# A change to a kernel

A Trainium2 kernel in raw Bass. Each change is traced through the code before it is run; then its result is given, and at the end why.

## The inputs

From the reference program:

~~~python
kernel_name = 'mk_sandwich_d1_jaxref_r4_3cd17d'
~~~

The reference program's inputs, by name, type and shape:

~~~text
L0_attn_x: float32 [4, 2048, 256]
L0_attn_qkv_w: float32 [768, 256]
L0_attn_proj_w: float32 [256, 256]
L0_attn_proj_b: float32 [256]
L0_attn_curvature: float32 [1, 4, 1, 1]
L0_ffn_ln_gamma: float32 [256]
L0_ffn_ln_beta: float32 [256]
L0_ffn_mu: float32 [256, 16, 16]
L0_ffn_scale: float32 [1]
L0_ffn_w1: float32 [16, 256, 64]
L0_ffn_b1: float32 [16, 64]
L0_ffn_w2: float32 [16, 64, 256]
L0_ffn_b2: float32 [16, 256]
~~~

## The kernel

This version passes the check below. Parts that the changes do not touch are left out, as marked.

~~~python
from contextlib import ExitStack
import concourse.bass as bass
from concourse import mybir
F32 = mybir.dt.float32
BF16 = mybir.dt.bfloat16
ALU = mybir.AluOpType
ACT = mybir.ActivationFunctionType
AX_X = mybir.AxisListType.X
B, T, C = 4, 2048, 256
P = 128
NT = T // P
H, HD = 16, 16
G = 4
NG = H // G
N_STD, N_COS, N_HYP = 6, 6, 4
E, S, HID = 16, 16, 64
SLOTS = E * S
KROWS = 6 * HD + 6
PW = HD + 1
HW3 = 3 * PW
# ... lines 21 to 42 left out
def stack_rows():
    rows, row = [], 0
    for n in (3, 2, 1):
        rows += [("k", HD * row, 0, HD * n), ("k", 6 * HD + row, 3 * HD, n)]
        rows += [("q", HD * to, HD * (3 - n), HD) for to in range(row, row + n)]
        rows.append(("q", 6 * HD + row, 3 * HD + 3 - n, n))
# ... lines 49 to 130 left out
U = 4
BANKED = ("chunk", "rows", "spread", "untranspose", "take")
def build_constants(nc, ctx, d):
    def sb(name, shape, dt=F32):
        return ctx.enter_context(nc.sbuf_tensor("k_" + name, shape, dt))
# ... lines 136 to 150 left out
def build_places(nc, ctx, k):
    def sb(name):
        return ctx.enter_context(nc.sbuf_tensor("k_" + name, [P, G, T], BF16))
    def sem(name):
        return ctx.enter_context(nc.semaphore(name))
    return dict(k, KS=[sb(f"KS{i}") for i in range(2)], QS=[sb(f"QS{i}") for i in range(2)],
                stack_loaded=[sem(f"stack_loaded{i}") for i in range(NG)],
                v_stored=[sem(f"v_stored{i}") for i in range(2)],
                parts_stored=[sem(f"parts_stored{i}") for i in range(2)])
# ... lines 160 to 184 left out
                                 compare_op=ALU.is_ge, fill=-BIG, base=0, channel_multiplier=-1))
            made(g.affine_select(out=k["pos_upb"][:, :], in_=k["zero"][:, :], pattern=[[1, P]],
                                 compare_op=ALU.is_ge, fill=BIG, base=0, channel_multiplier=-1))
            made(g.affine_select(out=k["neg_lowb"][:, :], in_=k["zero"][:, :], pattern=[[-1, P]],
                                 compare_op=ALU.is_ge, fill=-BIG, base=0, channel_multiplier=1))
            made(g.tensor_copy(k["identb"][:, :], k["ident"][:, :]))
        @block.vector
        def _(dve):
            dve.wait_ge(curv_loaded, 16)
            nc.vector.reciprocal(k["inv_c"][:, :], k["curv"][:, :]).then_inc(inv_made, 1)
        @block.scalar
        def _(act):
            act.wait_ge(inv_made, 1)
            nc.scalar.activation(k["root"][:, :], k["inv_c"][:, :], ACT.Sqrt)
PARTS = 64
def load_stack_rows(sp, k, d, b, g, at, i):
    side, to, row, rows = STACK_ROWS[i]
    part = d["parts_h"][b, "qk".index(side), G * g:G * g + G, :, :]
    if side == "k" or rows == HD:
        src = part[:, row:row + rows, :].rearrange("h r t -> r h t")
    else:
        src = part[:, row, :].partition_broadcast(rows)
    sp.dma_start(k["KS" if side == "k" else "QS"][at][to:to + rows, :, :], src).then_inc(k["stack_loaded"][at], 16)
NGRP = B * NT // U
FAC = 11
def block_project(nc, k, d):
    ctx = ExitStack()
    with ctx:
        def sb(name, shape, dt=F32):
            return ctx.enter_context(nc.sbuf_tensor("a_" + name, shape, dt))
        def ps(name, dt=F32):
            return ctx.enter_context(nc.psum_tensor("a_" + name, [P, 2048 // (4 if dt == F32 else 2)], dt))
        def sem(name):
            return ctx.enter_context(nc.semaphore("a_" + name))
        w = sb("w", [P, 2, 3 * C])
        cos = sb("cos", [P, NT, 8])
        sin = sb("sin", [P, NT, 8])
        X = sb("X", [P, 3, U, C])
        xn = sb("xn", [P, U, C])
        xT = sb("xT", [P, U, 2, P])
        T1 = sb("T1", [P, U, 64, 8])
        T2 = sb("T2", [P, U, 64, 8])
        QK = sb("QK", [P, 2, U, 2 * C])
        SQ = sb("SQ", [P, 2 * U, 10 * HD])
        V = sb("V", [P, 2, NG, U, G, PW])
        F = sb("F", [P, U, 2, H])
        N2 = sb("N2", [P, 2 * U, 10])
        RN = sb("RN", [P, U, 2, N_COS])
        HN = sb("HN", [P, U, 2, N_HYP])
        HT = sb("HT", [P, U, 2, N_HYP])
        AU = sb("AU", [P, U, 2, N_HYP])
        AR = sb("AR", [P, U, 2, N_HYP])
        AP3 = sb("AP3", [P, U, 2 * N_HYP, 3], BF16)
# ... lines 238 to 245 stand in the diff
        v_bank = [ps(f"v{i}") for i in range(2)]
        tq_bank, tk_bank = ps("tq", BF16), ps("tk", BF16)
        w_loaded, filled = sem("w_loaded"), sem("filled")
        x_loaded = [sem(f"x_loaded{i}") for i in range(3)]
        bs_done, var_ready, std_ready, rstd_ready = map(sem, ["bs_done", "var_ready", "std_ready", "rstd_ready"])
        xn_ready, xt_psum, xt_ready, qkv_done, rot_done, qk_ready, v_ready = map(
            sem, ["xn_ready", "xt_psum", "xt_ready", "qkv_done", "rot_done", "qk_ready", "v_ready"])
        sq_done, roots_ready, fac_step = map(sem, ["sq_done", "roots_ready", "fac_step"])
        sc_done, hi_done, r_done, mid_done, lo_done, aug_done, tq_done, tk_done, evq_done, evk_done = map(
            sem, ["sc_done", "hi_done", "r_done", "mid_done", "lo_done", "aug_done", "tq_done", "tk_done",
                  "evq_done", "evk_done"])
        v_stored, parts_stored = k["v_stored"], k["parts_stored"]
        FILLED = 5 + N_HYP
        def group_of(i):
            return i // U, i % U
        with nc.Block() as block:
            @block.sync
            def _(sp):
                def load_x(m):
                    b, j = divmod(m, NT // U)
                    sp.dma_start(X[:, m % 3, :, :], d["x"][b, j * QT:(j + 1) * QT, :].rearrange(
                        "(n p) c -> p n c", p=P)).then_inc(x_loaded[m % 3], 16)
                load_x(0)
                sp.dma_start(w[:, :, :], d["wqkv"].rearrange("(k p) n -> p k n", p=P)).then_inc(w_loaded, 16)
                sp.dma_start(cos[:, :, :], d["cos"].rearrange("(n p) f -> p n f", p=P)).then_inc(w_loaded, 16)
                sp.dma_start(sin[:, :, :], d["sin"].rearrange("(n p) f -> p n f", p=P)).then_inc(w_loaded, 16)
# ... lines 272 to 278 stand in the diff
                    if m < NGRP:
                        b, j = divmod(m, NT // U)
                        sp.wait_ge(v_ready, (m + 1) * U)
# ... lines 282 to 300 stand in the diff
                for g, i in early:
                    load_stack_rows(sp, k, d, 0, g, (COS_G, HYP_G).index(g) ^ 1, i)
                for i in range(2):
                    sp.wait_ge(v_stored[i], (NGRP // 2) * 16)
            @block.gpsimd
# ... lines 306 to 314 stand in the diff
                pool.wait_ge(filled, 5)
                for h in range(N_HYP):
                    g.tensor_scalar(F[:, :, 1, 12 + h], F[:, :, 1, 12 + h], k["curv"][:, h:h + 1], -1.0,
                                    ALU.mult, ALU.mult).then_inc(filled, 1)
                pool.wait_ge(filled, FILLED)
                def rotate(i):
                    m, u = group_of(i)
                    pool.wait_ge(rot_done, i + 1)
                    if i >= 2 * U:
                        pool.wait_ge(sc_done, i - 2 * U + 1)
                    qk = QK[:, m % 2, u, :].rearrange("p (a s f) -> p a s f", s=2, f=8)
                    t1 = T1[:, u, :, :].rearrange("p (a s) f -> p a s f", s=2)
                    t2 = T2[:, u, :, :].rearrange("p (a s) f -> p a s f", s=2)
                    g.tensor_tensor(qk[:, :, 0, :], t1[:, :, 0, :], t2[:, :, 1, :], ALU.add)
# ... lines 329 to 346 stand in the diff
                        rotate(now)
                    if m:
                        added(m - 1)
                    if m < NGRP:
                        rotate(now + 1)
                    if m:
                        rest(old)
                        rest(old + 1)
                    if m < NGRP:
                        rotate(now + 2)
                    if m:
                        rest(old + 2)
                        rest(old + 3)
                    if m < NGRP:
                        rotate(now + 3)
            @block.vector
            def _(dve):
                v = nc.vector
                dve.wait_ge(w_loaded, 16 * 3)
                dve.wait_ge(filled, FILLED)
                def variance(m):
                    x, s = stats[m % 2], st[m % 2]
                    dve.wait_ge(x_loaded[m % 3], (m // 3 + 1) * 16)
                    for u in range(U):
                        v.bn_stats(x[:, u, :], X[:, m % 3, u, :]).then_inc(bs_done, 1)
                    dve.wait_ge(bs_done, (m + 1) * U)
                    if m >= 2:
                        dve.wait_ge(xn_ready, (m - 1) * U)
                    pick = x[:, :, :].rearrange("p n s -> p s n")
                    v.tensor_tensor(s[:, 0, :], pick[:, 1, :], pick[:, 4, :], ALU.add).then_inc(var_ready, 1)
                    v.tensor_tensor(s[:, 1, :], pick[:, 1, :], pick[:, 4, :], ALU.subtract).then_inc(var_ready, 1)
                    v.tensor_tensor(s[:, 2, :], pick[:, 2, :], pick[:, 5, :], ALU.add).then_inc(var_ready, 1)
                    dve.wait_ge(var_ready, m * VAR + 3)
                    v.tensor_tensor(s[:, 4, :], s[:, 1, :], s[:, 1, :], ALU.mult).then_inc(var_ready, 1)
                    dve.wait_ge(var_ready, m * VAR + 4)
                    v.scalar_tensor_tensor(out=s[:, 3, :], in0=s[:, 4, :], scalar=C / 4.0, in1=s[:, 2, :],
                                           op0=ALU.mult, op1=ALU.add).then_inc(var_ready, 1)
                def normal(m):
                    s = st[m % 2]
                    dve.wait_ge(std_ready, m + 1)
                    v.reciprocal(s[:, 5, :], s[:, 4, :]).then_inc(rstd_ready, 1)
                    dve.wait_ge(rstd_ready, m * 2 + 1)
                    v.scalar_tensor_tensor(out=s[:, 0, :], in0=s[:, 0, :], scalar=-0.5, in1=s[:, 5, :], op0=ALU.mult,
                                           op1=ALU.mult).then_inc(rstd_ready, 1)
                def rotate(i):
                    m, u = group_of(i)
                    n = i % NT
                    dve.wait_ge(qkv_done, i + 1)
                    if i >= U:
                        dve.wait_ge(qk_ready, i - U + 1)
                    src = qk_bank[i % 2][:, :].rearrange("p (a f) -> p a f", f=8)
                    v.tensor_tensor(T1[:, u, :, :], src, cos[:, n:n + 1, :].to_broadcast([P, 64, 8]), ALU.mult)
# ... lines 399 to 405 stand in the diff
                    v.tensor_tensor(HN[:, :, :, :].rearrange("p n q h -> p (n q) h"), N2[:, :, 6:10],
                                    k["inv_c"][:, :].unsqueeze(1).to_broadcast([P, 2 * U, N_HYP]),
                                    ALU.add).then_inc(fac_step, 1)
                def factors(m):
                    n = m * FAC
                    dve.wait_ge(roots_ready, m + 1)
                    v.tensor_scalar(RN[:, :, :, :], RN[:, :, :, :], 1e-12, None, ALU.max).then_inc(fac_step, 1)
                    v.tensor_copy(AU[:, :, 0, :], HT[:, :, 0, :]).then_inc(fac_step, 1)
                    v.tensor_tensor(AU[:, :, 1, :], HT[:, :, 1, :],
                                    k["curv"][:, :].unsqueeze(1).to_broadcast([P, U, N_HYP]),
                                    ALU.mult).then_inc(fac_step, 1)
                    dve.wait_ge(fac_step, n + 3)
                    v.reciprocal(F[:, :, :, 6:12], RN[:, :, :, :]).then_inc(fac_step, 1)
                    aug = AU[:, :, :, :].rearrange("p n q h -> p n (q h)")
                    left = AR[:, :, :, :].rearrange("p n q h -> p n (q h)")
                    dve.wait_ge(fac_step, n + 5)
                    if m:
                        dve.wait_ge(aug_done, 2 * m)
                    v.tensor_copy(AP3[:, :, :, 0], aug).then_inc(fac_step, 1)
                    dve.wait_ge(fac_step, n + 6)
                    v.tensor_scalar(F[:, :, 0, 6:12], F[:, :, 0, 6:12], HD ** 0.5, None, ALU.mult).then_inc(fac_step, 1)
                    dve.wait_ge(fac_step, n + 7)
                    v.tensor_tensor(left, aug, AP3[:, :, :, 0], ALU.subtract).then_inc(fac_step, 1)
                    dve.wait_ge(fac_step, n + 9)
                    v.tensor_copy(AP3[:, :, :, 1], left).then_inc(fac_step, 1)
                    dve.wait_ge(fac_step, n + 10)
                    v.tensor_tensor(AP3[:, :, :, 2], left, AP3[:, :, :, 1], ALU.subtract).then_inc(fac_step, 1)
# ... lines 433 to 449 stand in the diff
                    if m >= 2 and u == 0:
                        dve.wait_ge(parts_stored[m % 2], (m // 2) * PARTS)
                    v.tensor_copy(TS[0:2 * HW3, m % 2, 0, :, u * P:(u + 1) * P],
# ... lines 453 to 486 stand in the diff
                act.wait_ge(filled, FILLED)
                def deviation(m):
                    act.wait_ge(var_ready, (m + 1) * VAR)
                    a.activation(st[m % 2][:, 4, :], st[m % 2][:, 3, :], ACT.Sqrt, bias=k["eps_ln"][:, :],
                                 scale=1.0 / C).then_inc(std_ready, 1)
                def normalize(i):
                    m, u = group_of(i)
                    act.wait_ge(rstd_ready, m * 2 + 2)
                    if i >= U:
                        act.wait_ge(xt_psum, i - U + 1)
                    a.activation(xn[:, u, :], X[:, m % 3, u, :], ACT.Identity, bias=st[m % 2][:, 0, u:u + 1],
                                 scale=st[m % 2][:, 5, u:u + 1]).then_inc(xn_ready, 1)
                def copy_x(i):
                    m, u = group_of(i)
                    act.wait_ge(xt_psum, i + 1)
                    if i >= U:
                        act.wait_ge(qkv_done, i - U + 1)
                    a.copy(xT[:, u, :, :].rearrange("p k t -> p (k t)"), xt_bank[i % 2][:, 0:C]).then_inc(xt_ready, 1)
                def copy_v(i):
                    m, u = group_of(i)
                    act.wait_ge(qkv_done, i + 1)
                    if m >= 2 and u == 0:
# ... lines 509 to 519 stand in the diff
                    a.activation(RN[:, :, :, :], N2[:, :, 0:6].rearrange("p (n q) h -> p n q h", q=2), ACT.Sqrt)
                    a.activation(HT[:, :, :, :], HN[:, :, :, :], ACT.Sqrt).then_inc(roots_ready, 1)
# ... lines 522 to 534 stand in the diff
                    if m >= 2 and u == 0:
                        act.wait_ge(parts_stored[m % 2], (m // 2) * PARTS)
                    a.copy(TS[0:2 * HW3, m % 2, 1, :, u * P:(u + 1) * P],
                           tk_bank[0:2 * HW3, :].rearrange("p (a t) -> p a t", t=P)).then_inc(evk_done, 1)
# ... lines 539 to 574 stand in the diff
                pe.wait_ge(w_loaded, 16 * 3)
                def turn(i):
                    u = i % U
                    pe.wait_ge(xn_ready, i + 1)
                    if i >= 2:
                        pe.wait_ge(xt_ready, i - 1)
                    for c in range(2):
                        ins = t.transpose(xt_bank[i % 2][:, c * P:(c + 1) * P], xn[:, u, c * P:(c + 1) * P],
                                          k["ident"][:, :])
                    ins.then_inc(xt_psum, 1)
                def project(i):
                    u = i % U
# ... lines 587 to 592 stand in the diff
                                 stop=(c == 1))
                    for c in range(2):
                        ins = t.matmul(v_bank[i % 2][:, 0:C], xT[:, u, c, :], w[:, c, 2 * C:3 * C],
                                       start=(c == 0), stop=(c == 1))
                    ins.then_inc(qkv_done, 1)
                def turn_parts(i):
                    m, u = group_of(i)
                    pe.wait_ge(lo_done, i + 1)
# ... lines 601 to 607 stand in the diff
                        ins = t.transpose(tq_bank[0:2 * HW3, a * P:(a + 1) * P], parts[:, a, :], k["identb"][:, :])
                    ins.then_inc(tq_done, 1)
                    if i:
                        pe.wait_ge(evk_done, i)
                    for a in range(H // 2):
# ... lines 613 to 632 stand in the diff
    pick = stats[:, :, :].rearrange("p n s -> p s n")
    v.tensor_tensor(st[:, 0, :], pick[:, 1, :], pick[:, 4, :], ALU.add).then_inc(var_ready, 1)
    v.tensor_tensor(st[:, 1, :], pick[:, 1, :], pick[:, 4, :], ALU.subtract).then_inc(var_ready, 1)
    v.tensor_tensor(st[:, 2, :], pick[:, 2, :], pick[:, 5, :], ALU.add).then_inc(var_ready, 1)
    dve.wait_ge(var_ready, b * VAR + 3)
    v.tensor_tensor(st[:, 4, :], st[:, 1, :], st[:, 1, :], ALU.mult).then_inc(var_ready, 1)
    dve.wait_ge(var_ready, b * VAR + 4)
    v.scalar_tensor_tensor(out=st[:, 3, :], in0=st[:, 4, :], scalar=C / 4.0, in1=st[:, 2, :], op0=ALU.mult,
                           op1=ALU.add).then_inc(var_ready, 1)
    dve.wait_ge(std_ready, b + 1)
    v.reciprocal(st[:, 5, :], st[:, 4, :]).then_inc(rstd_ready, 1)
    dve.wait_ge(rstd_ready, b * 2 + 1)
    v.scalar_tensor_tensor(out=st[:, 0, :], in0=st[:, 0, :], scalar=-0.5, in1=st[:, 5, :], op0=ALU.mult,
                           op1=ALU.mult).then_inc(rstd_ready, 1)
NTILE = B * NG * NQT
MSPLIT = 5
HYP_DVE, HYP_ACT = 5, 5
def block_attend(nc, k, d):
    passes, where = hyp_passes()
    flow, chain, ends = side_plan(where)
    SLOTS_ALL = NSLOT + 4
    order = [t for s in range(SLOTS_ALL) for t in flow[s]]
    banked = [t for t in order if t[0] in BANKED]
    NB = len(banked)
    bank_of = {t: n for n, t in enumerate(banked)}
    splits = [t for t in order if t[0] == "split"]
    tile_of = {(b, g, qt): n for n, (_, b, g, qt) in enumerate(ends)}
    diag_hyp = [n for n in range(NK) if UNITS[n % NU][1] >= JB * UNITS[n % NU][0]]
    stack_at, stack_nth, v_at, v_nth = {}, {}, {}, {}
    place = {HYP_G: 0, COS_G: 1, MIX_G: 2, STD_G: 3}
    for b in range(B):
        for g in range(NG):
            stack_at[b, g] = place[g]
            stack_nth[b, g] = sum(x == place[g] for x in stack_at.values())
        place[HYP_G], place[MIX_G], place[STD_G] = place[MIX_G], place[STD_G], place[HYP_G]
        for i, g in enumerate((COS_G, MIX_G, STD_G)):
            v_at[b, g], v_nth[b, g] = (3 * b + i) % 2, (3 * b + i) // 2 + 1
        v_at[b, HYP_G], v_nth[b, HYP_G] = 2, b + 1
    TWO, THREE = 2, 3
    ctx = ExitStack()
    with ctx:
        def sb(name, shape, dt=F32):
            return ctx.enter_context(nc.sbuf_tensor("b_" + name, shape, dt))
        def ps(name, shape, dt=F32):
            return ctx.enter_context(nc.psum_tensor("b_" + name, shape, dt))
        def sem(name):
            return ctx.enter_context(nc.semaphore("b_" + name))
        E = sb("E", [P, 2, G, QT])
        EH = sb("EH", [P, 1, G, QT])
        A = sb("A", [P, 3, G, QT])
        M = sb("M", [P, G, QT])
        V = sb("V", [P, 3, NT, G * PW])
        OS = sb("OS", [P, 2, QT])
        YT = sb("YT", [P, 2, JB, G * HD])
# ... lines 687 to 708 left out
        sq_done, ln1_done, root_done, sum_dve, sum_pool, ln2_done, ln3_done, rec_done, sub_done = map(
            sem, ["sq_done", "ln1_done", "root_done", "sum_dve", "sum_pool", "ln2_done", "ln3_done", "rec_done",
# ... lines 711 to 721 left out
        with nc.Block() as block:
            @block.sync
            def _(sp):
# ... lines 725 to 751 left out
                for i in range(2):
                    sp.wait_ge(k["parts_stored"][i], (NGRP // 2) * PARTS)
                load_stack(0, MIX_G)
                load_stack(0, STD_G)
                def paced(s, first, b, g):
                    i, rest = divmod(s - first, PACE)
# ... lines 758 to 904 left out
            def _(act):
# ... lines 906 to 933 left out
                def log_of_square(n):
                    x = hyp_tile(EH, n)
                    act.wait_ge(sq_done, 2 * n + 2)
# ... lines 937 to 972 left out
            def _(pool):
                g = nc.gpsimd
                pool.sem_inc(sum_pool, 1)
                def square(n, half):
# ... lines 977 to 982 left out
                    g.tensor_tensor(hyp_tile(EH, n, half), x, x, ALU.mult).then_inc(sq_done, 1)
# ... lines 984 to 987 left out
                def subtract(n, half):
# ... lines 989 to 994 left out
                    ins = g.tensor_tensor(x, x, M[:, hh, c0:QT], ALU.subtract)
# ... lines 996 to 1002 left out
                for n in range(NK + 1):
# ... lines 1004 to 1008 left out
                    if n:
                        subtract(n - 1, 0)
                        subtract(n - 1, 1)
            @block.vector
            def _(dve):
# ... lines 1014 to 1040 left out
                def split(b, g, qt, before):
# ... lines 1042 to 1053 left out
                    v.tensor_tensor(res, row, part[:, :, :, 0], ALU.subtract).then_inc(split_step, 1)
# ... lines 1055 to 1057 left out
                    v.tensor_tensor(part[:, :, :, 2], res, part[:, :, :, 1], ALU.subtract).then_inc(split_step, 1)
                def side_task(task, before):
# ... lines 1060 to 1092 left out
                    else:
                        tile = task[1]
                        o = src[:, :].rearrange("p (a w) -> p a w", w=32)
                        v.reciprocal(RZ[:, tile % 2, :], o[:, :, HD]).then_inc(rz_ready, 1)
                        dve.wait_ge(rz_ready, tile + 1)
                        dve.wait_ge(y_stored[tile % 2], (tile // 2 + 1) * 16)
                        v.tensor_tensor(YT[:, tile % 2, :, :].rearrange("p j (h e) -> p (j h) e", e=HD),
                                        o[:, :, 0:HD], RZ[:, tile % 2, :].unsqueeze(2).to_broadcast(
                                            [P, JB * G, HD]), ALU.mult).then_inc(side_free, 1)
                def evacuate(tile):
                    _, b, g, qt = ends[tile]
                    if g == HYP_G:
                        n = b * NU + UNITS.index((qt, JB * (qt + 1) - 1))
                        dve.wait_ge(pvh_done, n + 1 + THREE)
                    else:
                        n = plain_slot(b, g, qt, JB * (qt + 1) - 1) // 2
                        dve.wait_ge(pv_done, n + 1 + TWO)
                    v.tensor_copy(OS[:, tile % 2, :], obank[g == HYP_G][:, :]).then_inc(os_ready, 1)
                before = -1
                for s in range(SLOTS_ALL):
# ... lines 1113 to 1115 left out
                    for tile, end in enumerate(ends):
                        if end[0] == s:
                            evacuate(tile)
# ... lines 1119 to 1125 left out
def block_experts(nc, k, d):
    ctx = ExitStack()
    with ctx:
        def sb(name, shape, dt=F32):
            return ctx.enter_context(nc.sbuf_tensor("c_" + name, shape, dt))
# ... lines 1131 to 1178 left out
        (weights, filled, prep, mu_psum, mu_root, x_loaded, y_loaded, out_stored) = map(
            sem, ["weights", "filled", "prep", "mu_psum", "mu_root", "x_loaded", "y_loaded", "out_stored"])
# ... lines 1181 to 1200 left out
        with nc.Block() as block:
# ... lines 1202 to 1241 left out
            def _(pool):
                g = nc.gpsimd
                pool.sem_inc(out_stored, 16 * ND)
                g.memset(ones[:, :], 1.0).then_inc(filled, 1)
                g.memset(XN[:, :, C:CW], 1.0).then_inc(filled, 1)
                g.memset(SO[:, :, C:CW], 1.0).then_inc(filled, 1)
# ... lines 1248 to 1256 left out
            def _(dve):
# ... lines 1258 to 1265 left out
                dve.wait_ge(filled, 3)
# ... lines 1267 to 1274 left out
                with dve.Fori(0, B) as b:
# ... lines 1276 to 1356 left out
                    for m in range(ND):
                        t_ = slice(m * DC, (m + 1) * DC)
                        v.tensor_tensor(D[:, t_, :], L[:, t_, :], si_bank[1][:, 0:SLOTS].unsqueeze(1).to_broadcast(
                            [P, DC, SLOTS]), ALU.subtract).then_inc(d_sub, 1)
# ... lines 1361 to 1401 left out
            def _(act):
# ... lines 1403 to 1413 left out
                with act.Fori(0, B) as b:
                    with act.Fori(0, NT // U) as m:
                        for u in range(U):
# ... lines 1417 to 1419 left out
                            a.copy(yT[:, u, :, :].rearrange("p k t -> p (k t)"),
# ... lines 1421 to 1440 left out
                    def copy_xn(m):
                        for u in range(U):
# ... lines 1443 to 1445 left out
                            a.copy(yT[:, u, :, :].rearrange("p k t -> p (k t)"),
                                   tp_half[u]).then_inc(xnt_ready, 1)
                    def combine_exp(m):
# ... lines 1449 to 1453 left out
                        for u in range(U):
                            i, n = b * NT + m * U + u, m * U + u
                            act.wait_ge(ect_psum, i + 1 - u + (u | 1))
                            a.copy(ECT[:, :, bass.ds(m * U * P + u * P, P)],
# ... lines 1458 to 1480 left out
            def _(pe):
# ... lines 1482 to 1489 left out
                with pe.Fori(0, B) as b:
# ... lines 1491 to 1494 left out
                    def turn(out, src):
                        for c in range(2):
                            ins = t.transpose(out[:, c * P:(c + 1) * P], src[:, c * P:(c + 1) * P], k["ident"][:, :])
                        return ins
# ... lines 1499 to 1501 left out
                    for n in range(NT + 2):
                        if n < NT:
                            pe.wait_ge(yt_ready, b * NT + (n | 1) + 1)
                            turn(tp_half[n % U], Y[:, n, :]).then_inc(yt_psum, 1)
# ... lines 1506 to 1512 left out
                    def turn_xn(m):
                        for n in range(U * m, U * m + U):
                            pe.wait_ge(xn_ready, b * NT + n + 1)
                            pe.wait_ge(xnt_ready, b * NT + (n | 1) + 1)
                            turn(tp_half[n % U], XN[:, n, :]).then_inc(xnt_psum, 1)
# ... lines 1518 to 1526 left out
                    for m in range(NT // U):
                        if m + 1 < NT // U:
                            logits(m + 1)
                        for n in range(U * m, U * m + U):
# ... lines 1531 to 1534 left out
                            turn(et_half[n % U], EC[:, n, :]).then_inc(ect_psum, 1)
# ... lines 1536 to 1538 left out
                    turn(si_bank[0], cmax[:, :]).then_inc(cmaxT_psum, 1)
# ... lines 1540 to 1584 left out
HEADS = [*range(N_STD), *range(N_STD + N_HYP, H), *range(N_STD, N_STD + N_HYP)]
def build(nc, **d):
    with ExitStack() as ctx:
        d["parts"] = nc.dram_tensor("parts", (B, 2, H // 2, 2 * HW3, T), BF16, kind="Internal").ap()
        d["parts_h"] = d["parts"].rearrange("b q a (x r) t -> b q (a x) r t", x=2)
# ... lines 1590 to 1598 left out
def kernel(**inputs):
# ... lines 1600 to 1603 left out
    frequency = 1.0 / 10000.0 ** (np.arange(0, HD, 2, dtype=np.float32) / np.float32(HD))
    angle = np.outer(np.arange(T, dtype=np.float32), frequency.astype(np.float32)).astype(np.float32)
    arrays = {
        "x": x,
        "wqkv": inputs["L0_attn_qkv_w"].reshape(3, H, HD, C)[:, HEADS].reshape(3 * C, C).T,
        "wproj": inputs["L0_attn_proj_w"].reshape(C, H, HD)[:, HEADS].reshape(C, C).T,
# ... lines 1610 to 1630 left out
~~~

## The check

Each version is built for the chip and then run in the instruction-level simulator with its race detector on. The run must end, and the outputs must be finite and agree with the reference within bounds. A version can fail by a data race, a semaphore race, a deadlock, NaN or inf, wrong values, a read of memory that it has not written, or a refusal by the build. The simulator fills memory that was never written with NaN and refuses most reads of bytes that still belong to an earlier tile.

## Change 1, to the kernel above

~~~diff
--- before.py
+++ after.py
@@ -238,8 +238,7 @@
         stats = [sb(f"stats{i}", [P, U, 6]) for i in range(2)]
         st = [sb(f"st{i}", [P, 6, U]) for i in range(2)]
         QKS = sb("QKS", [P, U, 2 * H, HD])
-        R = sb("R", [P, U, 2 * H, HD])
-        ST = sb("ST", [P, U, 2 * H, HW3], BF16)
+        ST = sb("ST", [P, 2, U, 2 * H, HW3], BF16)
         TS = sb("TS", [P, 2, 2, H // 2, QT], BF16)
         xt_bank = [ps(f"xt{i}") for i in range(2)]
         qk_bank = [ps(f"qk{i}") for i in range(2)]
@@ -272,7 +271,7 @@
                 load_x(1)
                 load_x(2)
                 early = [(g, i) for g in (COS_G, HYP_G) for i in range(STACK_DMAS)]
-                for m in range(NGRP + 1):
+                for m in range(NGRP + 2):
                     if m + 3 < NGRP:
                         sp.wait_ge(xn_ready, (m + 1) * U)
                         load_x(m + 3)
@@ -282,19 +281,19 @@
                         sp.dma_start(d["v_dram"][b, :, :, j * U:(j + 1) * U, :].rearrange("g p n x -> p g n x"),
                                      V[:, m % 2, :, :, :, :].rearrange("p g n h x -> p g n (h x)")
                                      ).then_inc(v_stored[m % 2], 16)
-                    if m:
-                        b, j = divmod(m - 1, NT // U)
-                        sp.wait_ge(evq_done, m * U)
-                        sp.wait_ge(evk_done, m * U)
+                    if m >= 2:
+                        b, j = divmod(m - 2, NT // U)
+                        sp.wait_ge(evq_done, (m - 1) * U)
+                        sp.wait_ge(evk_done, (m - 1) * U)
                         for qk in range(2):
                             for r0, r1 in ((0, 96), (96, 2 * HW3)):
                                 sp.dma_start(d["parts"][b, qk, :, r0:r1, j * QT:(j + 1) * QT].rearrange(
-                                    "a r t -> r a t"), TS[r0:r1, (m - 1) % 2, qk, :, :]
-                                ).then_inc(parts_stored[(m - 1) % 2], 16)
-                    if m == NT // U + 2:
+                                    "a r t -> r a t"), TS[r0:r1, m % 2, qk, :, :]
+                                ).then_inc(parts_stored[m % 2], 16)
+                    if m == NT // U + 3:
                         for i in range(2):
                             sp.wait_ge(parts_stored[i], (NT // U // 2) * PARTS)
-                    if m >= NT // U + 2:
+                    if m >= NT // U + 3:
                         for g, i in early[:3]:
                             load_stack_rows(sp, k, d, 0, g, (COS_G, HYP_G).index(g) ^ 1, i)
                         early = early[3:]
@@ -306,9 +305,9 @@
             def _(pool):
                 g = nc.gpsimd
                 g.memset(V[:, :, :, :, :, HD:PW], 1.0).then_inc(filled, 1)
-                g.memset(ST[:, :, :, 3 * HD:HW3], 1.0).then_inc(filled, 1)
+                g.memset(ST[:, :, :, :, 3 * HD:HW3], 1.0).then_inc(filled, 1)
                 pool.wait_ge(filled, 2)
-                g.memset(ST[:, :, 0:H, 3 * HD:HW3], 0.0).then_inc(filled, 1)
+                g.memset(ST[:, :, :, 0:H, 3 * HD:HW3], 0.0).then_inc(filled, 1)
                 g.memset(F[:, :, :, :], 1.0).then_inc(filled, 1)
                 pool.wait_ge(filled, 4)
                 g.memset(F[:, :, 0, 0:N_STD], HD ** -0.5).then_inc(filled, 1)
@@ -329,18 +328,16 @@
                     g.tensor_tensor(qk[:, :, 1, :], t1[:, :, 1, :], t2[:, :, 0, :], ALU.subtract).then_inc(qk_ready, 1)
                 def added(m):
                     pool.wait_ge(fac_step, (m + 1) * FAC)
-                    if m:
-                        pool.wait_ge(tk_done, m * U)
+                    if m >= 2:
+                        pool.wait_ge(tk_done, (m - 1) * U)
                     for qk in range(2):
-                        g.tensor_copy(ST[:, :, qk * H + 12:qk * H + 16, 3 * HD:HW3],
+                        g.tensor_copy(ST[:, m % 2, :, qk * H + 12:qk * H + 16, 3 * HD:HW3],
                                       AP3[:, :, qk * 4:qk * 4 + 4, :]).then_inc(aug_done, 1)
                 def rest(i):
                     m, u = group_of(i)
                     pool.wait_ge(hi_done, i + 1)
-                    if i >= U:
-                        pool.wait_ge(mid_done, i - U + 1)
-                        pool.wait_ge(lo_done, i - U + 1)
-                    g.tensor_tensor(R[:, u, :, :], QKS[:, u, :, :], ST[:, u, :, 0:HD], ALU.subtract).then_inc(r_done, 1)
+                    g.tensor_tensor(QKS[:, u, :, :], QKS[:, u, :, :], ST[:, m % 2, u, :, 0:HD],
+                                    ALU.subtract).then_inc(r_done, 1)
                 for m in range(NGRP + 1):
                     now, old = m * U, (m - 1) * U
                     if m < NGRP:
@@ -399,7 +396,7 @@
                     v.tensor_tensor(T2[:, u, :, :], src, sin[:, n:n + 1, :].to_broadcast([P, 64, 8]),
                                     ALU.mult).then_inc(rot_done, 1)
                 def lengths(m):
-                    dve.wait_ge(sq_done, m + 1)
+                    dve.wait_ge(sq_done, (m + 1) * U)
                     v.tensor_reduce(N2[:, :, :], SQ[:, :, :].rearrange("p m (h e) -> p m h e", e=HD), AX_X,
                                     ALU.add).then_inc(fac_step, 1)
                     dve.wait_ge(fac_step, m * FAC + 1)
@@ -433,17 +430,17 @@
                 def scaled(i):
                     m, u = group_of(i)
                     dve.wait_ge(fac_step, m * FAC + 8)
+                    dve.wait_ge(qk_ready, i + 1)
                     if i >= U:
-                        dve.wait_ge(hi_done, i - U + 1)
-                        dve.wait_ge(r_done, i - U + 1)
+                        dve.wait_ge(mid_done, i - U + 1)
                     v.tensor_tensor(QKS[:, u, :, :], QK[:, m % 2, u, :].rearrange("p (h e) -> p h e", e=HD),
                                     F[:, u, :, :].rearrange("p q h -> p (q h)").unsqueeze(2).to_broadcast(
                                         [P, 2 * H, HD]), ALU.mult).then_inc(sc_done, 1)
                 def low(i):
                     m, u = group_of(i)
                     dve.wait_ge(mid_done, i + 1)
-                    v.tensor_tensor(ST[:, u, :, 2 * HD:3 * HD], R[:, u, :, :], ST[:, u, :, HD:2 * HD],
-                                    ALU.subtract).then_inc(lo_done, 1)
+                    v.tensor_tensor(ST[:, m % 2, u, :, 2 * HD:3 * HD], QKS[:, u, :, :],
+                                    ST[:, m % 2, u, :, HD:2 * HD], ALU.subtract).then_inc(lo_done, 1)
                 def evacuate(i):
                     m, u = group_of(i)
                     dve.wait_ge(tq_done, i + 1)
@@ -453,34 +450,44 @@
                                   tq_bank[0:2 * HW3, :].rearrange("p (a t) -> p a t", t=P)).then_inc(evq_done, 1)
                 variance(0)
                 normal(0)
-                for m in range(NGRP + 1):
-                    now, old = m * U, (m - 1) * U
-                    if m:
+                variance(1)
+                normal(1)
+                for m in range(NGRP + 2):
+                    now, old, out = m * U, (m - 1) * U, (m - 2) * U
+                    mid = 1 <= m <= NGRP
+                    if m < NGRP:
+                        rotate(now)
+                    if mid:
                         lengths(m - 1)
-                    if m < NGRP:
-                        rotate(now)
-                    if m:
                         factors(m - 1)
+                    if m >= 2:
+                        evacuate(out)
+                    if m < NGRP:
+                        rotate(now + 1)
+                    if mid:
                         for u in range(U):
                             scaled(old + u)
-                    if m < NGRP:
-                        rotate(now + 1)
-                    if m + 1 < NGRP:
-                        variance(m + 1)
+                    if m >= 2:
+                        evacuate(out + 1)
+                    if m + 2 < NGRP:
+                        variance(m + 2)
                     if m < NGRP:
                         rotate(now + 2)
-                    if m:
+                    if m >= 2:
+                        evacuate(out + 2)
+                    if mid:
                         low(old)
                         low(old + 1)
-                    if m + 1 < NGRP:
-                        normal(m + 1)
+                    if m + 2 < NGRP:
+                        normal(m + 2)
                     if m < NGRP:
                         rotate(now + 3)
-                    if m:
+                    if mid:
                         low(old + 2)
+                    if m >= 2:
+                        evacuate(out + 3)
+                    if mid:
                         low(old + 3)
-                        for u in range(U):
-                            evacuate(old + u)
             @block.scalar
             def _(act):
                 a = nc.scalar
@@ -509,11 +516,12 @@
                         act.wait_ge(v_stored[m % 2], (m // 2) * 16)
                     a.copy(V[:, m % 2, :, u, :, 0:HD], v_bank[i % 2][:, 0:C].rearrange(
                         "p (g h e) -> p g h e", g=NG, e=HD)).then_inc(v_ready, 1)
-                def squares(m):
-                    act.wait_ge(qk_ready, (m + 1) * U)
+                def squares(i):
+                    m, u = group_of(i)
+                    act.wait_ge(rot_done, i + 1)
                     if m:
                         act.wait_ge(fac_step, (m - 1) * FAC + 1)
-                    a.activation(SQ[:, :, :], QK[:, m % 2, :, :].rearrange("p n (q c) -> p (n q) c", q=2)[
+                    a.activation(SQ[:, 2 * u:2 * u + 2, :], qk_bank[i % 2][:, :].rearrange("p (q c) -> p q c", q=2)[
                         :, :, N_STD * HD:C], ACT.Square).then_inc(sq_done, 1)
                 def roots(m):
                     act.wait_ge(fac_step, m * FAC + 2)
@@ -522,13 +530,13 @@
                 def high(i):
                     m, u = group_of(i)
                     act.wait_ge(sc_done, i + 1)
-                    if i >= U:
-                        act.wait_ge(tk_done, i - U + 1)
-                    a.copy(ST[:, u, :, 0:HD], QKS[:, u, :, :]).then_inc(hi_done, 1)
+                    if m >= 2:
+                        act.wait_ge(tk_done, i - 2 * U + 1)
+                    a.copy(ST[:, m % 2, u, :, 0:HD], QKS[:, u, :, :]).then_inc(hi_done, 1)
                 def middle(i):
                     m, u = group_of(i)
                     act.wait_ge(r_done, i + 1)
-                    a.copy(ST[:, u, :, HD:2 * HD], R[:, u, :, :]).then_inc(mid_done, 1)
+                    a.copy(ST[:, m % 2, u, :, HD:2 * HD], QKS[:, u, :, :]).then_inc(mid_done, 1)
                 def evacuate(i):
                     m, u = group_of(i)
                     act.wait_ge(tk_done, i + 1)
@@ -539,36 +547,61 @@
                 deviation(0)
                 for u in range(U):
                     normalize(u)
-                for m in range(NGRP + 1):
-                    now, old = m * U, (m - 1) * U
-                    if m < NGRP:
-                        copy_x(now)
-                        copy_x(now + 1)
-                    if m:
-                        squares(m - 1)
+                deviation(1)
+                copy_x(0)
+                copy_x(1)
+                for m in range(NGRP + 2):
+                    now, old, out = m * U, (m - 1) * U, (m - 2) * U
+                    mid = 1 <= m <= NGRP
+                    if m < NGRP:
+                        copy_v(now)
+                        squares(now)
+                    if mid:
                         roots(m - 1)
                     if m < NGRP:
-                        copy_v(now)
                         copy_x(now + 2)
+                    if m >= 2:
+                        evacuate(out)
+                    if m < NGRP:
                         copy_v(now + 1)
+                        squares(now + 1)
                         copy_x(now + 3)
-                    if m:
-                        for u in range(U):
-                            high(old + u)
+                    if mid:
+                        high(old)
+                        high(old + 1)
+                    if m >= 2:
+                        evacuate(out + 1)
+                    if mid:
+                        high(old + 2)
+                        high(old + 3)
                     if m < NGRP:
                         copy_v(now + 2)
+                        squares(now + 2)
+                    if m + 1 < NGRP:
+                        normalize(now + U)
+                        normalize(now + U + 1)
+                    if m >= 2:
+                        evacuate(out + 2)
+                    if m + 2 < NGRP:
+                        deviation(m + 2)
+                    if mid:
+                        middle(old)
+                        middle(old + 1)
+                    if m + 1 < NGRP:
+                        copy_x(now + U)
+                    if m < NGRP:
                         copy_v(now + 3)
+                        squares(now + 3)
+                    if mid:
+                        middle(old + 2)
+                        middle(old + 3)
                     if m + 1 < NGRP:
-                        deviation(m + 1)
-                    if m:
-                        for u in range(U):
-                            middle(old + u)
+                        normalize(now + U + 2)
+                        normalize(now + U + 3)
+                    if m >= 2:
+                        evacuate(out + 3)
                     if m + 1 < NGRP:
-                        for u in range(U):
-                            normalize(now + U + u)
-                    if m:
-                        for u in range(U):
-                            evacuate(old + u)
+                        copy_x(now + U + 1)
             @block.tensor
             def _(pe):
                 t = nc.tensor
@@ -587,6 +620,7 @@
                     pe.wait_ge(xt_ready, i + 1)
                     if i >= 2:
                         pe.wait_ge(rot_done, i - 1)
+                        pe.wait_ge(sq_done, i - 1)
                         pe.wait_ge(v_ready, i - 1)
                     for c in range(2):
                         t.matmul(qk_bank[i % 2][:, :], xT[:, u, c, :], w[:, c, 0:2 * C], start=(c == 0),
@@ -601,7 +635,7 @@
                     pe.wait_ge(hi_done, i + 1)
                     pe.wait_ge(mid_done, i + 1)
                     pe.wait_ge(aug_done, 2 * m + 2)
-                    parts = ST[:, u, :, :].rearrange("p (a x) w -> p a (x w)", x=2)
+                    parts = ST[:, m % 2, u, :, :].rearrange("p (a x) w -> p a (x w)", x=2)
                     if i:
                         pe.wait_ge(evq_done, i)
                     for a in range(H // 2):
@@ -613,20 +647,32 @@
                         ins = t.transpose(tk_bank[0:2 * HW3, a * P:(a + 1) * P], parts[:, 8 + a, :],
                                           k["identb"][:, :])
                     ins.then_inc(tk_done, 1)
-                for m in range(NGRP + 1):
-                    now, old = m * U, (m - 1) * U
-                    if m < NGRP:
-                        turn(now)
-                        turn(now + 1)
+                turn(0)
+                turn(1)
+                for m in range(NGRP + 2):
+                    now, out = m * U, (m - 2) * U
+                    if m < NGRP:
                         project(now)
+                    if m >= 2:
+                        turn_parts(out)
+                    if m < NGRP:
                         turn(now + 2)
                         project(now + 1)
+                    if m >= 2:
+                        turn_parts(out + 1)
+                    if m < NGRP:
                         turn(now + 3)
                         project(now + 2)
+                    if m >= 2:
+                        turn_parts(out + 2)
+                    if m + 1 < NGRP:
+                        turn(now + U)
+                    if m < NGRP:
                         project(now + 3)
-                    if m:
-                        for u in range(U):
-                            turn_parts(old + u)
+                    if m + 1 < NGRP:
+                        turn(now + U + 1)
+                    if m >= 2:
+                        turn_parts(out + 3)
 VAR = 5
 def layer_norm_stats(nc, dve, stats, st, b, var_ready, std_ready, rstd_ready):
     v = nc.vector
~~~

### Trace

1. Hunks in diff order.
 - Buffers: `R` goes; `ST` gains a leading axis of 2.
 - Sync: the loop has NGRP+2 trips, stores group m-2 from `TS[..., m % 2, ...]`, and starts the early loads at m = 7.
 - Pool: two `ST` memsets are widened. `added` waits on `tk_done` one group later. `rest` writes `QKS` in place without the `mid_done`/`lo_done` waits.
 - DVE: `lengths` waits `sq_done` (m+1)*U. `scaled` waits `qk_ready` and `mid_done`. `low` reads `QKS`. Evacuation moves one group later, and variance runs two groups ahead.
 - ACT: `squares` is per tile and reads `qk_bank` in PSUM. `high`/`middle` use `ST[m%2]`. The loop is reordered.
 - PE: `project` also waits `sq_done`. `turn_parts` reads `ST[m%2]` and runs one group later.

2. Does the SBUF growth fit? `R` frees 4*32*16*4 = 8192 B and `ST` adds 4*32*51*2 = 13056 B, so the net is +4864 B. The printed a_ buffers, taking QT = 512, are: w 6144, cos/sin 1024, X 12288, xn and xT 8192, T1/T2 16384, QK 16384, SQ 5120, V 8704, F 512, N2 320, five small ones 960, AP3 288, stats/st 384, QKS 8192, ST 26112, TS 32768. These come to 143776. KS/QS add 65536, giving 209312 B. The Trainium skill gives about 208 KiB usable, which leaves about 3680. The constants are declared in left-out lines; the ones visible by name (ident, identb, zero and some masks of 128 columns) come to roughly 2 to 3 KB. The sum is tight and cannot be completed, but nothing printed exceeds the limit. PSUM still has 2+2+2+1+1 = 8 banks.

3. Is the square of unrotated data right? `squares` now reads `qk_bank[i % 2]` as (q c), columns 96:256, into `SQ[:, 2*u:2*u+2]`. The old index was (n q), so slot 2u+q matches. Rotation by cos/sin of one angle keeps each pair's sum of squares, and `lengths` only sums over e within a head. The values agree up to rounding.

4. Can ACT and DVE meet in one PSUM bank? The skill's PSUM page says even two readers on one bank and quadrant collide. DVE reads the bank twice in `rotate`, and the second read carries `rot_done`; DVE is strict FIFO. `squares(i)` waits `rot_done >= i+1`, so both reads are over. DVE then goes to the other bank. PE rewrites the bank in `project(i+2)`, which waits `rot_done >= i+1` and `sq_done >= i+1`. This closes for i = 0 and for i = 63 alike.

5. `SQ` reuse: `squares(i)` for m >= 1 waits `fac_step >= (m-1)*11+1`, the reduce of group m-1. For m = 1 that is 1, issued by `lengths(0)` in DVE trip 1 after `rotate(4)`. `lengths(0)` needs `sq_done` 4, met in ACT trip 0. There is no cycle.

6. Does `scaled` still see `QK`? Formerly the order came through `squares`. The new `dve.wait_ge(qk_ready, i + 1)` replaces it. Pool's overwrite of `QK[m%2]` waits `sc_done >= i-2U+1`, and no other reader is left.

7. In-place `QKS`: the chain is scaled, then high (`sc_done`), rest (`hi_done`), middle (`r_done`), low (`mid_done`). The next `scaled(i)` waits `mid_done >= i-3`, which covers high, rest and middle of i-4. What of `low(i-4)`, which also reads `QKS[u]`? It is on DVE and earlier in program order. `scaled(i)` also waits `fac_step >= m*11+8`, a count that DVE instructions issued after `low(i-4)` raise, so that read is over.

8. `ST` halves: `high(i)` for m >= 2 waits `tk_done >= i-7`, the last transpose of tile i-8, and PE completes matmuls in order, so the tq transposes are over as well. `middle` and `low` follow by chain. `added(m)` waits `tk_done >= (m-1)*4`, covering all tiles through group m-2, the same half. Both memsets precede everything through `filled`. The second memset's leading 2 and 4 fold into one stride, leaving dims 8, 16, 3, a legal pattern. `turn_parts` reads `ST[m%2]` after lo, hi, mid and `aug_done` 2m+2.

9. `TS`: evacuation of group g >= 2 waits `parts_stored[g%2] >= (g//2)*64`. Sync stores group g at trip g+2, and (g+2)%2 = g%2, so slot and semaphore agree; four DMAs times 16 equal PARTS. At m = 7 groups 0 to 5 are issued and sync waits for 128 on each. Could group 4's increments fill that count? Its evacuation already waited for 128 on semaphore 0, so its DMAs start later. The same holds for group 5. Early loads run over trips 7 to 16, which is 10 trips, as 6 to 15 was before.

10. Is there a deadlock at the start? PE does turn 0 and 1. ACT does deviation(0), normalize 0..3, deviation(1), copy_x 0 and 1. DVE does variance and normal for 0 and 1. `normal(1)` needs `std_ready` 2, which needs variance(1) and normalize 0..3, and the latter use `normal(0)`; all are issued earlier. `x_loaded` for 0..2 is issued at once.

11. Middle trip m = 5 (now 20, old 16, out 12).
 - PE: project(20) needs copy_x(20), done in ACT trip 4. turn_parts(12) needs low(12) from DVE trip 4, `evq_done` and `evk_done` 12. turn(22) needs `xt_ready` 21.
 - ACT's copy_x(22) precedes evacuate(12) and needs only those.
 - turn_parts(13) needs `evk_done` 13, set by evacuate(12) before copy_x(23), which waits on turn(23).
 - squares(21) needs DVE rotate(21), behind factors(4) (roots already issued) and evacuate(12).
 - high(16) needs scaled(16), which needs `mid_done` 13.
 - squares(22) needs rotate(22), behind variance(7): it needs `xn_ready` 24 and load_x(7), issued in sync trip 4 on `xn_ready` 20.
 - normalize(24) needs normal(6), from DVE trip 4.
 - rotate(23) sits behind normal(7), which needs deviation(7), issued earlier in ACT trip 5, and low(17), after middle(17).
 - middle(16) needs Pool rest(16), after Pool's rotate(21) and added(4) with `tk_done` 12.
 - turn(24) and turn(25) need copy_x(22) and copy_x(23). turn_parts(15) and evacuate(15) close the trip.
 Every wait points backward.

12. Double-ahead statistics: variance(m+2) rewrites `st[m%2]` after `xn_ready >= (m+1)*4`, when normalize of group m has finished reading it. load_x(m+3) waits the same count before overwriting `X[m%3]`, whose variance is long past.

13. Last trips: at m = 15 no turn or normalize for group 16 is issued. At m = 16 the mid stages of group 15 run, Pool's loop ending there as well. At m = 17 only evacuation and stores remain. The attend block waits `parts_stored` 8*64 on each, met by groups 14 and 15.

14. Weighing: no hazard survived. The riskiest new access is ACT's `squares` read of `qk_bank`, closed by `act.wait_ge(rot_done, i + 1)` and PE's `pe.wait_ge(sq_done, i - 1)`. What stays open is the SBUF total, whose constants are left out. The forecast is a pass.

Verdict before the run: it passes the check (chance of passing: 83 in 100).

### Result

The version passed the check. It also gave the right result on a Trainium2 chip.

## Why change 1 passed

A near version failed with a data race:

~~~text
PsumBankConflict: PSUM bank conflict (core 0): Activation READ(a_qk0) and the earlier DVE READ(a_qk0) both use PSUM bank 2, partitions 0-31, and nothing orders them: the earlier instruction is DVE instruction #25 and engine Activation is only synchronized with DVE instructions through #21.
Prior Instruction I-795 : DVE TensorTensor out=[dt.float32@a_T2_set:[[2048, 128], [1, 512]]] in=[dt.float32@a_qk0_set:[[512, 128], [1, 512]], dt.float32@a_sin_set:[[128, 128], [0, 64], [1, 8]]] op=AluOpType.mult  update:S[a_rot_done]++1
[cut]
~~~

From that version to this one:

~~~diff
--- before.py
+++ after.py
@@ -519,5 +519,5 @@
                 def squares(i):
                     m, u = group_of(i)
-                    act.wait_ge(qkv_done, i + 1)
+                    act.wait_ge(rot_done, i + 1)
                     if m:
                         act.wait_ge(fac_step, (m - 1) * FAC + 1)
@@ -555,6 +555,6 @@
                     mid = 1 <= m <= NGRP
                     if m < NGRP:
+                        copy_v(now)
                         squares(now)
-                        copy_v(now)
                     if mid:
                         roots(m - 1)
@@ -564,6 +564,6 @@
                         evacuate(out)
                     if m < NGRP:
+                        copy_v(now + 1)
                         squares(now + 1)
-                        copy_v(now + 1)
                         copy_x(now + 3)
                     if mid:
@@ -576,6 +576,6 @@
                         high(old + 3)
                     if m < NGRP:
+                        copy_v(now + 2)
                         squares(now + 2)
-                        copy_v(now + 2)
                     if m + 1 < NGRP:
                         normalize(now + U)
@@ -591,6 +591,6 @@
                         copy_x(now + U)
                     if m < NGRP:
+                        copy_v(now + 3)
                         squares(now + 3)
-                        copy_v(now + 3)
                     if mid:
                         middle(old + 2)
~~~

The place where this change could most easily break is the new `squares(i)`. It no longer squares the rotated `QK` in SBUF. Instead, ACT reads `qk_bank[i % 2]`, the PSUM bank that DVE reads twice in `rotate(i)`. The PSUM skill page states the deciding rule: two engines must not access one bank and quadrant at the same time, ACT reads against DVE reads included.

`act.wait_ge(rot_done, i + 1)` keeps this right. `rot_done` is incremented by the second DVE read, the `T2` multiply. The `T1` multiply precedes it in DVE's FIFO.

In the near version `squares` waited on `qkv_done, i + 1`. That orders ACT behind the matmuls but not behind DVE. The message names this pair: an Activation read of `a_qk0` and the DVE TensorTensor that writes `T2` and carries `update:S[a_rot_done]++1`, with nothing ordering them. `copy_v` waits on `qkv_done`, so it supplies no order with DVE.

On the other side, PE's `pe.wait_ge(sq_done, i - 1)` in `project` holds the next matmul into that bank until ACT's read is done.

The squares remain valid before rotation: rotating by one angle preserves each pair's sum of squares, and `lengths` sums within a head. This version passed the simulator and a chip run; the near version on a chip: not run.

The trace in hindsight. The forecast was right. Step 4 decided it, naming the read-against-read collision and both waits that order it.

Step 2 is false in its sizes. "five small ones 960" should be 704, because `N_HYP` is 4: `RN` takes 192 B and `HN`, `HT`, `AU`, `AR` take 128 B each. "AP3 288" should be 192. So "143776" is 143424, "209312" is 208960, and "3680" is about 3,900.

Its "roughly 2 to 3 KB" for the constants rested on left-out lines and was a guess. The successful build settles that everything fitted. The completed runs bear out the no-deadlock finding of steps 10 and 11.

Two closing clauses of the trace are inexact, without effect on the verdict. In step 11, `evacuate(15)` does not close the trip: ACT still runs `copy_x(25)` after it, and DVE still runs `low(19)`. In step 13, "only evacuation and stores remain" leaves out PE's `turn_parts` of group 15, which also runs at m = 17.

To carry over. When an ACT stage is moved from an SBUF copy to the PSUM bank that DVE also reads, check that something orders it against DVE's reads there (here, its wait on the semaphore of the last one), not only against the matmul. Check too that the next matmul into the bank waits for the new reader.
